# A change to a kernel

A Trainium2 kernel in raw Bass. Each change is traced through the code before it is run; then its result is given, and at the end why.

## The inputs

From the reference program:

~~~python
kernel_name = 'mk_decoder_postln_d1_seqx_r4_5cdad1'
~~~

The reference program's inputs, by name, type and shape:

~~~text
x: float32 [16, 256, 512]
ctx_2048: float32 [16, 256, 512]
L0_xattn_ssm_kernel: float32 [32, 512]
L0_xattn_D: float32 [32]
L0_ffn_router_w: float32 [16, 512]
L0_ffn_router_bias: float32 [16]
L0_ffn_Wu: float32 [16, 512, 256]
L0_ffn_Wg: float32 [16, 512, 256]
L0_ffn_Wd: float32 [16, 256, 512]
L0_ffn_Su: float32 [1, 512, 512]
L0_ffn_Sg: float32 [1, 512, 512]
L0_ffn_Sd: float32 [1, 512, 512]
~~~

## The kernel

This version passes the check below. Parts that the changes do not touch are left out, as marked.

~~~python
from contextlib import ExitStack
import concourse.bass as bass
import concourse.mybir as mybir
F32 = mybir.dt.float32
F32R = mybir.dt.float32r
I32 = mybir.dt.int32
U32 = mybir.dt.uint32
ALU = mybir.AluOpType
ACT = mybir.ActivationFunctionType
AX = mybir.AxisListType
P = 128
EPS = 1e-5
def wait(eng, sem, count):
    if not (isinstance(count, int) and count <= 0):
        eng.wait_ge(sem, count)
def hold(eng, sem, count, passed):
    wait(eng, sem, count)
    eng.sem_inc(passed, 1)
def pipelined(eng, n, ring, steps):
    for k in range(ring):
        for step, lag in steps:
            if k >= lag:
                step(k - lag, k - lag, 0)
    with eng.Fori(1, n // ring) as i:
        for k in range(ring):
            for step, lag in steps:
                step(i * ring + (k - lag), (k - lag) % ring, i + (k - lag) // ring)
    for k in range(max(lag for _, lag in steps)):
        for step, lag in steps:
            if lag > k:
                t = n + k - lag
                step(t, t % ring, t // ring)
def decoder_layer(nc, x, ctx, conv_kernel, conv_d, router_w, router_b, w_up, w_gate, w_down,
                  s_up, s_gate, s_down, out, phases=9):
    B, N, D = x.shape
    SEG, HD = 128, 32
    NSEG = B * N // SEG
    HALF = SEG // 2
    NC = D // P
    PAIRS = D // (2 * HD)
    SCALE = float(HD) ** -0.5
    H, L = conv_kernel.shape
    DH = N // H
    ND = DH // 2 + 1
    EXT = DH + DH // 2
    NT = B * N // P
    KW = L + P
    W = DH * B
    assert W == P
    assert DH == 8 and ND == 5
    KV_FAR, KV_MID, KV = 2 * W, 2 * W + W // 2, 4 * W + W // 2
    E, TOPK = router_w.shape[0], 2
    F = w_up.shape[2]
    FC = F // P
    FS = s_up.shape[2]
    SC = FS // P
    NX = NT * TOPK + E
    GT = 512 // P
    GROUPS = NT // GT
    WC = NC + FC
    ZP = 64
    ZR = NX * P // H // ZP
    x_rows = x.rearrange("b n d -> (b n) d")
    x1r = nc.dram_tensor("x1_reversed", (B * N, D), F32).ap()
    krev = nc.dram_tensor("kernel_reversed", (H, KW), F32)
    krev_rows = krev.ap()
    hankel = bass.AP(krev, 0, [[KW, H], [1, P], [1, L]])
    xg = nc.dram_tensor("sorted_rows", (NX * P, D), F32).ap()
    yg = nc.dram_tensor("sorted_results", (NX * P, D), F32).ap()
    with ExitStack() as scope:
        def sem(name):
            return scope.enter_context(nc.semaphore(name))
        def keep(name, shape, dt=F32):
            return scope.enter_context(nc.sbuf_tensor(name, shape, dt))
        ps = scope.enter_context(nc.psum_tensor("ps", [P, 8, 512], F32))
        ident = keep("ident", [P, P])
        x2 = keep("x2", [P, NT, D])
        n_st = keep("n_st", [P, 8, 6])
        n_mv = keep("n_mv", [P, 8, 2])
        n_ve = keep("n_ve", [P, 8])
        n_ln = keep("n_ln", [P, 8])
        n_y0 = keep("n_y0", [P, 8])
        n_t = keep("n_t", [P, 8, 2])
        n_rstd = keep("n_rstd", [P, 8])
        n_nb = keep("n_nb", [P, 8])
# ... lines 86 to 88 left out
        r_slot = keep("r_slot", [P, TOPK, NT], U32)
        r_w = keep("r_w", [P, TOPK, NT])
# ... lines 91 to 95 left out
        def sba(name, shape, dt=F32):
            return a_scope.enter_context(nc.sbuf_tensor(name, shape, dt))
        AR = 8
# ... lines 99 to 109 left out
        def sbc(name, shape, dt=F32):
            return c_scope.enter_context(nc.sbuf_tensor(name, shape, dt))
        CR = 8
# ... lines 113 to 123 left out
        c_zb = sbc("c_zb", [P, NC, ND - 2, W])
        zeros = sbc("zeros", [ZP, D])
        c_scope.close()
        m_scope = ExitStack()
        def sbm(name, shape, dt=F32):
            return m_scope.enter_context(nc.sbuf_tensor(name, shape, dt))
        m_sw = sbm("m_sw", [P, NC, 512])
        m_swh = sbm("m_swh", [P, 3, NC, 512], F32R)
        m_swl = sbm("m_swl", [P, 3, NC, 512], F32R)
        m_x = sbm("m_x", [P, GT, D])
# ... lines 134 to 144 left out
        r_iotat = sbm("r_iotat", [1, NX])
        r_tri = sbm("r_tri", [P, P])
        r_ones = sbm("r_ones", [P, NT * E])
        r_l, r_lb, r_q, r_o1, r_o2, r_m, r_pos, r_tot = (
            sbm(f"r_t{i}", [P, NT * E]) for i in range(8))
        r_cmp = r_q[0:1, :]
        r_s1, r_s2, r_s3 = (sbm(f"r_u{i}", [P, NT]) for i in range(3))
        r_e1, r_e2, r_e3, r_e4 = (sbm(f"r_e{i}", [P, E]) for i in range(4))
        r_ei = sbm("r_ei", [P, E], I32)
        m_scope.close()
        e_scope = ExitStack()
        def sbe(name, shape, dt=F32):
            return e_scope.enter_context(nc.sbuf_tensor(name, shape, dt))
        e_w = sbe("e_w", [P, 2, WC * 512])
        e_wh = sbe("e_wh", [P, 2 * WC * 512], F32R)
        e_wl = sbe("e_wl", [P, 2 * WC * 512], F32R)
        XR = 4
# ... lines 162 to 166 left out
        e_hTh = sbe("e_hTh", [P, 2, F], F32R)
        e_hTl = sbe("e_hTl", [P, 2, F], F32R)
        e_y = sbe("e_y", [P, XR, D])
        e_scope.close()
        o_scope = ExitStack()
        OR = 4
        o_g = o_scope.enter_context(nc.sbuf_tensor("o_g", [P, OR, TOPK, D], F32))
        o_s = o_scope.enter_context(nc.sbuf_tensor("o_s", [P, OR, D], F32))
        o_y = o_scope.enter_context(nc.sbuf_tensor("o_y", [P, OR, D], F32))
        o_scope.close()
        l_st, l_mv, l_ve = sem("stats_ready"), sem("moments_ready"), sem("variance_eps_ready")
        l_ln, l_y0, l_nt = sem("log_ready"), sem("rstd_guess_ready"), sem("newton_steps")
        l_nm = sem("norm_scales_ready")
        s_held = sem("lone_waits_passed")
        s_ident0, s_ident = sem("ident_zeroed"), sem("ident_made")
        s_parity = sem("parity_made")
        s_kin = sem("kernel_loaded")
        s_rev0, s_rev = sem("kernel_row_zeroed"), sem("kernel_row_reversed")
        s_revd = sem("kernel_row_with_d")
# ... lines 186 to 202 left out
        a_x1m = sem("a_x1_made")
        a_sto = [sem(f"a_x1_stored{u}") for u in range(4)]
        ck_in = [sem(f"context_loaded{u}") for u in range(4)]
        cg_in = [sem(f"c_g_loaded{u}") for u in range(4)]
        c_kTp, c_qTp = sem("c_kT_in_psum"), sem("c_qT_in_psum")
        c_kTs, c_qTs = sem("c_kT_copied"), sem("c_qT_copied")
        c_ghd, c_gld = sem("c_g_high_done"), sem("c_g_low_done")
# ... lines 210 to 216 left out
        r_in, r_bin = sem("r_weights_loaded"), sem("r_bias_loaded")
        r_con, r_con0 = sem("r_constants_made"), sem("r_ones_made")
        r_wT, r_wTh, r_wTl = sem("r_weightsT_in_psum"), sem("r_weightsT_high"), sem("r_weightsT_low")
        r_xs = sem("r_rows_staged")
        r_xT, r_xTh, r_xTl = sem("r_rowsT_in_psum"), sem("r_rowsT_high"), sem("r_rowsT_low")
        r_lg = sem("r_logits_ready")
        r_ch = sem("r_routing_steps")
        r_lc = sem("r_logits_copied")
        r_sh, r_ex = sem("r_logits_shifted"), sem("r_exp_done")
        r_mk, r_cn, r_cc = sem("r_mask_ready"), sem("r_counts_in_psum"), sem("r_counts_copied")
        r_sl, r_done = sem("r_slots_ready"), sem("r_tables_ready")
        r_sc = sem("sorted_rows_stored")
        m_win = sem("m_weights_loaded")
        m_wh, m_wl = sem("m_weights_high"), sem("m_weights_low")
        m_xs = sem("m_rows_staged")
        m_xT, m_xThd, m_xTld = sem("m_rowsT_in_psum"), sem("m_rowsT_high"), sem("m_rowsT_low")
        m_ug = sem("m_up_gate_ready")
        m_sd, m_hd = sem("m_silu_done"), sem("m_hidden_done")
        m_hh, m_hl = sem("m_hidden_high"), sem("m_hidden_low")
        m_y, m_ad = sem("m_result_ready"), sem("m_result_added")
        e_win = [sem(f"e_weights_loaded{u}") for u in range(2)]
        e_whd, e_wld = sem("e_weights_high"), sem("e_weights_low")
        e_xin = [sem(f"e_rows_loaded{u}") for u in range(XR)]
        e_xT, e_xThd, e_xTld = sem("e_rowsT_in_psum"), sem("e_rowsT_high"), sem("e_rowsT_low")
        e_ug, e_sd, e_hd = sem("e_up_gate_ready"), sem("e_silu_done"), sem("e_hidden_done")
# ... lines 242 to 244 left out
        o_in = [sem(f"o_gathered{u}") for u in range(OR)]
        o_a1, o_a2 = sem("o_first_expert_added"), sem("o_second_expert_added")
        o_ym = sem("o_rows_made")
        o_sto = [sem(f"o_stored{u}") for u in range(OR)]
        def barrier(name):
            s = sem(name)
            def meet(eng):
                eng.drain().then_inc(s, 1)
                eng.wait_ge(s, 5)
            return meet
# ... lines 255 to 259 left out
        def rows_of_head(dram_rows, h):
            return dram_rows.rearrange("(b h i) d -> h i b d", b=B, i=DH)[bass.ds(h, 1)].rearrange(
                "o i b d -> (o i) b d")
        @block.sync
        def _(sp):
            sp.dma_start(p_kern[:], conv_kernel).then_inc(s_kin, 16)
            sp.dma_start(p_d[:], conv_d.rearrange("(h o) -> h o", o=1)).then_inc(s_kin, 16)
            def halves(dram_rows, s):
                seg = dram_rows.rearrange("(s k two) d -> s two k d", k=HALF, two=2)[bass.ds(s, 1)]
                return [seg[:, p].rearrange("o k d -> (o k) d") for p in range(2)]
            def load(s, u, r):
                wait(sp, a_x1m, s - AR + 1)
                for p, rows in enumerate(halves(x_rows, s)):
                    sp.dma_start(a_x[p * HALF:(p + 1) * HALF, u, :], rows).then_inc(x_in[u], 16)
            def store(s, u, r):
                sp.wait_ge(a_x1m, s + 1)
                for p, rows in enumerate(halves(x1r, s)):
                    sp.dma_start(rows, a_x1[p * HALF:(p + 1) * HALF, u % 4, :]).then_inc(a_sto[u % 4], 16)
            pipelined(sp, NSEG, AR, [(load, 0), (store, 7)])
            sp.wait_ge(s_rev0, 1)
            sp.wait_ge(s_revd, 1)
            sp.dma_start(krev_rows, p_rev[:]).then_inc(s_krev, 16)
            sp.wait_ge(s_krev, 16)
            for u in range(4):
                sp.wait_ge(a_sto[u], 32 * NSEG // 4)
            after_attention(sp)
            def load_head(h, u, r):
                wait(sp, c_kTp, h - 3)
                sp.dma_start(c_k[:, u % 4, :],
                             rows_of_head(ctx.rearrange("b n d -> (b n) d"), h)).then_inc(ck_in[u % 4], 16)
                wait(sp, c_gld, h - 3)
                sp.dma_start(c_g[:, u % 4, :], hankel[bass.ds(h, 1)].rearrange("o m s -> (o m) s")
                             ).then_inc(cg_in[u % 4], 16)
                wait(sp, c_x2, h - CR + 1)
                sp.dma_start(c_xr[:, u, :], rows_of_head(x1r, h)).then_inc(x_in[u], 16)
                sp.dma_start(xg.rearrange("(h p r) d -> h p r d", h=H, p=ZP)[bass.ds(h, 1)].rearrange(
                    "o p r d -> (o p) r d"), zeros[:].unsqueeze(1).to_broadcast([ZP, ZR, D])).then_inc(s_fill, 16)
            sp.wait_ge(s_zero, 1)
            pipelined(sp, H, CR, [(load_head, 0)])
            sp.wait_ge(s_fill, 16 * H)
            after_conv(sp)
            sp.dma_start(r_rw[:], router_w).then_inc(r_in, 16)
            sp.dma_start(r_b[:], bass.AP(router_b.tensor, router_b.offset, [[0, P], [1, E]])).then_inc(r_bin, 16)
            for n, w in enumerate((s_up, s_gate, s_down)):
                wait(sp, m_wl, n)
                sp.dma_start(m_sw[:], w[0].rearrange("(c p) n -> p c n", p=P)).then_inc(m_win, 16)
            sp.wait_ge(r_sc, 16 * TOPK * NT)
            after_shared(sp)
            def load_sorted(t, u, r):
                wait(sp, e_xT, t - XR + 1)
                sp.dma_start(e_x[:, u], xg[bass.ds(t * P, P)]).then_inc(e_xin[u], 16)
            def store_sorted(t, u, r):
                sp.wait_ge(e_yc, t + 1)
                sp.dma_start(yg[bass.ds(t * P, P)], e_y[:, u]).then_inc(e_sto[u], 16)
            pipelined(sp, NX, XR, [(load_sorted, 0), (store_sorted, 3)])
            for u in range(XR):
                sp.wait_ge(e_sto[u], 16 * NX // XR)
            after_experts(sp)
            def store_out(h, u, r):
                sp.wait_ge(o_ym, h + 1)
                sp.dma_start(rows_of_head(out.rearrange("b n d -> (b n) d"), h), o_y[:, u]).then_inc(o_sto[u], 16)
            pipelined(sp, NT, OR, [(store_out, 0)])
            for u in range(OR):
                sp.wait_ge(o_sto[u], 16 * NT // OR)
        @block.tensor
        def _(pe):
            pe.wait_ge(s_ident, 1)
# ... lines 327 to 419 left out
                last = nc.tensor.transpose(ps[:, 6, c * E:(c + 1) * E], r_rw[:, c * P:(c + 1) * P], ident[0:E, 0:E])
            last.then_inc(r_wT, 1)
            def x2_T(t, u, r):
                pe.wait_ge(r_xs, t + 1)
                wait(pe, r_xTl, t - 1)
                for c in range(NC):
                    last = nc.tensor.transpose(ps[:, u % 2, c * P:(c + 1) * P], m_x[:, u, c * P:(c + 1) * P], ident[:])
                last.then_inc(r_xT, 1)
# ... lines 428 to 444 left out
            pe.wait_ge(r_cc, 2)
            pe.wait_ge(m_wl, 3)
            def group_T(g, u, r):
                pe.wait_ge(m_xs, g + 1)
                wait(pe, m_ug, g * SC)
                for j in range(GT):
                    wait(pe, m_xTld, g * GT + (j - 1))
                    for c in range(NC):
                        last = nc.tensor.transpose(ps[:, j % 2, c * P:(c + 1) * P],
                                                   m_x[:, j, c * P:(c + 1) * P], ident[:])
                    last.then_inc(m_xT, 1)
# ... lines 456 to 519 left out
        def _(act):
# ... lines 521 to 554 left out
            def copy_k(h, u, r):
                wait(act, c_kvd, h - 1)
                copy_T(0, c_kT, u, c_kTp, c_kTs, h)
            def copy_q(h, u, r):
                wait(act, c_z, (h - 1) * 4)
                copy_T(1, c_qT, u, c_qTp, c_qTs, h)
# ... lines 561 to 581 left out
            def router_high(t, u, r):
                act.wait_ge(r_xT, t + 1)
                wait(act, r_lg, t - 1)
                nc.scalar.activation(m_xTh[:, :, u % 2 * P:(u % 2 + 1) * P],
                                     ps[:, u % 2, :].rearrange("p (c t) -> p c t", c=NC), ACT.Copy).then_inc(r_xTh, 1)
            pipelined(act, NT, 4, [(router_high, 0)])
            act.wait_ge(r_lg, NT)
            nc.scalar.activation(r_l[:], ps[:, 7, :], ACT.Copy).then_inc(r_lc, 1)
            act.wait_ge(r_sh, 1)
            nc.scalar.activation(r_q[:], r_q[:], ACT.Exp).then_inc(r_ex, 1)
            for n in range(3):
                act.wait_ge(m_win, 16 * (n + 1))
                nc.scalar.activation(m_swh[:, n], m_sw[:], ACT.Copy).then_inc(m_wh, 1)
            act.preload_act_table(ACT.Silu)
            def group_high(g, u, r):
                for j in range(GT):
                    act.wait_ge(m_xT, g * GT + (j + 1))
                    nc.scalar.activation(m_xTh[:, :, j * P:(j + 1) * P],
                                         ps[:, j % 2, :].rearrange("p (c t) -> p c t", c=NC), ACT.Copy
                                         ).then_inc(m_xThd, 1)
# ... lines 602 to 622 left out
            def copy_result(t, u, r):
                act.wait_ge(e_yp, t + 1)
                wait(act, e_sto[u], r * 16)
                nc.scalar.activation(e_y[:, u], ps[:, 6 + u % 2, :], ACT.Copy).then_inc(e_yc, 1)
            pipelined(act, NX, XR, [(hidden_high, 2), (sorted_high, 0), (sorted_silu, 1), (copy_result, 2)])
            act.preload_act_table_set("natural_log_exp_and_others")
            after_experts(act)
            def o_guess(h, u, r):
                act.wait_ge(l_ve, NSEG + NT + h + 1)
                nc.scalar.activation(n_ln[:, u:u + 1], n_ve[:, u:u + 1], ACT.Ln).then_inc(l_ln, 1)
                act.wait_ge(l_ln, NSEG + NT + h + 1)
                nc.scalar.activation(n_y0[:, u:u + 1], n_ln[:, u:u + 1], ACT.Exp, scale=-0.5).then_inc(l_y0, 1)
            def o_normalise(h, u, r):
                act.wait_ge(l_nm, NSEG + NT + h + 1)
                wait(act, o_sto[u], r * 16)
                nc.scalar.activation(o_y[:, u], o_s[:, u], ACT.Identity,
                                     bias=n_nb[:, u:u + 1], scale=n_rstd[:, u:u + 1]).then_inc(o_ym, 1)
            pipelined(act, NT, OR, [(o_guess, 0), (o_normalise, 1)])
        @block.vector
        def _(dve):
            dve.wait_ge(s_ident, 1)
# ... lines 644 to 688 left out
                def query(channel, shift, count):
                    return bass.AP(q.tensor, q.offset + channel * B, [list(q.ap[0]), [shift * B, count], [1, W]])
# ... lines 691 to 730 left out
            def low(dst, bank, high):
                return nc.vector.tensor_tensor(dst, bank, high.bitcast(F32), ALU.subtract)
# ... lines 733 to 739 left out
            def step(ins):
                steps[0] += 1
                ins.then_inc(r_ch, 1)
                dve.wait_ge(r_ch, steps[0])
            def by_expert(t):
                return t.rearrange("p (t e) -> p t e", e=E)
            def over_experts(t):
                return t.unsqueeze(2).to_broadcast([P, NT, E])
            def over_tiles(t):
                return t.unsqueeze(1).to_broadcast([P, NT, E])
            l3, lb3, q3, o13, o23, pos3 = (by_expert(t[:]) for t in (r_l, r_lb, r_q, r_o1, r_o2, r_pos))
            V = nc.vector
            dve.wait_ge(r_lc, 1)
            dve.wait_ge(r_bin, 16)
            dve.wait_ge(r_con, 4)
            step(V.tensor_tensor(lb3, l3, over_tiles(r_b[:]), ALU.add))
            for o3, prior in ((o13, None), (o23, o13)):
                if prior is not None:
                    step(V.scalar_tensor_tensor(lb3, prior, -3e38, lb3, ALU.mult, ALU.add))
                step(V.tensor_reduce(r_s1[:], lb3, AX.X, ALU.max))
                step(V.tensor_tensor(q3, lb3, over_experts(r_s1[:]), ALU.is_equal))
                step(V.scalar_tensor_tensor(q3, q3, float(-E), over_tiles(r_iota[:]), ALU.mult, ALU.add))
                step(V.tensor_reduce(r_s1[:], q3, AX.X, ALU.min))
                step(V.tensor_tensor(o3, q3, over_experts(r_s1[:]), ALU.is_equal))
            V.tensor_tensor(r_m[:], r_o1[:], r_o2[:], ALU.add).then_inc(r_mk, 1)
            step(V.tensor_reduce(r_s1[:], l3, AX.X, ALU.max))
            V.tensor_tensor(q3, l3, over_experts(r_s1[:]), ALU.subtract).then_inc(r_sh, 1)
            dve.wait_ge(r_ex, 1)
            step(V.tensor_reduce(r_s1[:], q3, AX.X, ALU.add))
            step(V.reciprocal(r_s1[:], r_s1[:]))
            step(V.tensor_tensor(q3, q3, over_experts(r_s1[:]), ALU.mult))
            step(V.tensor_tensor(pos3, q3, o13, ALU.mult))
            step(V.tensor_reduce(r_s1[:], pos3, AX.X, ALU.add))
            step(V.tensor_tensor(pos3, q3, o23, ALU.mult))
            step(V.tensor_reduce(r_s2[:], pos3, AX.X, ALU.add))
            step(V.tensor_tensor(r_s3[:], r_s1[:], r_s2[:], ALU.add))
            step(V.reciprocal(r_s3[:], r_s3[:]))
            step(V.tensor_tensor(r_w[:, 0], r_s1[:], r_s3[:], ALU.mult))
            step(V.tensor_tensor(r_w[:, 1], r_s2[:], r_s3[:], ALU.mult))
            dve.wait_ge(r_cn, 2)
            V.tensor_copy(r_pos[:], ps[:, 5, :]).then_inc(r_cc, 1)
            tot = r_tot[:].rearrange("p (e t) -> p e t", e=E)
            V.tensor_copy(tot, ps[:, 6, :].rearrange("p (t e) -> p e t", e=E)).then_inc(r_cc, 1)
# ... lines 783 to 794 left out
            step(V.tensor_tensor(before, before, r_e3[:].unsqueeze(2).to_broadcast([P, E, NT]), ALU.add))
            step(V.tensor_tensor(pos3, pos3, before.rearrange("p e t -> p t e"), ALU.add))
            for k, o3 in enumerate((o13, o23)):
                step(V.tensor_tensor(q3, pos3, o3, ALU.mult))
                step(V.tensor_reduce(r_s1[:], q3, AX.X, ALU.add))
                last = V.tensor_copy(r_slot[:, k], r_s1[:])
                last.then_inc(r_sl, 1)
                dve.wait_ge(r_sl, k + 1)
            ne, nx = E - 1, NX // 4
            for part in range(4):
                cmp = r_cmp[:, 0:nx * ne].rearrange("p (t e) -> p t e", e=ne)
                ts = slice(part * nx, (part + 1) * nx)
                step(V.tensor_tensor(cmp, r_iotat[:, ts].unsqueeze(2).to_broadcast([1, nx, ne]),
                                     r_e2[0:1, 0:ne].unsqueeze(1).to_broadcast([1, nx, ne]), ALU.is_ge))
# ... lines 809 to 829 left out
            def add_shared(g, u, r):
                for j in range(GT):
                    dve.wait_ge(m_y, g * GT + (j + 1))
                    row = x2[:, bass.ds(g * GT + j, 1), :].rearrange("p o d -> p (o d)")
                    nc.vector.tensor_tensor(row, ps[:, 2 + j % 2, :], row, ALU.add).then_inc(m_ad, 1)
            dve.wait_ge(r_sc, 16 * TOPK * NT)
            pipelined(dve, GROUPS, 2, [(hidden, 1), (group_low, 0), (add_shared, 1)])
            after_shared(dve)
            def sorted_low(t, u, r):
                dve.wait_ge(e_xThd, t + 1)
                low(e_xTl[:, u % 2], ps[:, u % 2, :], e_xTh[:, u % 2]).then_inc(e_xTld, 1)
            def sorted_hidden(t, u, r):
# ... lines 842 to 847 left out
                low(e_hTl[:, u % 2], ps[:, 4 + u % 2, 0:F], e_hTh[:, u % 2]).then_inc(e_hTld, 1)
            pipelined(dve, NX, XR, [(hidden_low, 2), (sorted_low, 0), (sorted_hidden, 1)])
            after_experts(dve)
            def combine(h, u, r):
                dve.wait_ge(o_in[u], (r + 1) * 32)
                wait(dve, o_ym, h - 3)
                row = x2[:, bass.ds(h, 1), :].rearrange("p o d -> p (o d)")
                nc.vector.scalar_tensor_tensor(o_s[:, u], o_g[:, u, 0], r_w[:, 0, bass.ds(h, 1)], row,
                                               ALU.mult, ALU.add).then_inc(o_a1, 1)
                dve.wait_ge(o_a1, h + 1)
                nc.vector.scalar_tensor_tensor(o_s[:, u], o_g[:, u, 1], r_w[:, 1, bass.ds(h, 1)], o_s[:, u],
                                               ALU.mult, ALU.add).then_inc(o_a2, 1)
                dve.wait_ge(o_a2, h + 1)
                nc.vector.bn_stats(n_st[:, u], o_s[:, u]).then_inc(l_st, 1)
                hold(dve, l_st, NSEG + NT + h + 1, s_held)
                nc.vector.bn_aggr(n_mv[:, u], n_st[:, u]).then_inc(l_mv, 1)
                dve.wait_ge(l_mv, NSEG + NT + h + 1)
                nc.vector.tensor_scalar(n_ve[:, u:u + 1], n_mv[:, u, 1:2], EPS, None, ALU.add).then_inc(l_ve, 1)
            pipelined(dve, NT, OR, [(combine, 0)])
        @block.gpsimd
        def _(pool):
            nc.gpsimd.memset(ident[:], 0.0).then_inc(s_ident0, 1)
            pool.wait_ge(s_ident0, 1)
            nc.gpsimd.affine_select(out=ident[:], in_=ident[:], compare_op=ALU.not_equal, fill=1.0, base=0,
                                    pattern=[[-1, P]], channel_multiplier=1).then_inc(s_ident, 1)
            def spread_probs(s, u, r):
# ... lines 874 to 919 left out
            pool.wait_ge(r_con0, 1)
            nc.gpsimd.affine_select(out=r_tri[:], in_=r_tri[:], compare_op=ALU.is_gt, fill=0.0, base=0,
                                    pattern=[[1, P]], channel_multiplier=-1).then_inc(r_con, 1)
            def stage_row(t, u, r):
                hold(pool, r_xT, t - 3, s_held)
                nc.gpsimd.tensor_copy(m_x[:, u], x2[:, bass.ds(t, 1), :].rearrange("p o d -> p (o d)")
                                      ).then_inc(r_xs, 1)
            pipelined(pool, NT, 4, [(stage_row, 0)])
            for n in range(3):
                pool.wait_ge(m_wh, n + 1)
                nc.gpsimd.tensor_tensor(m_swl[:, n], m_sw[:], m_swh[:, n].bitcast(F32), ALU.subtract).then_inc(m_wl, 1)
            pool.wait_ge(r_sl, TOPK)
            for t in range(NT):
                for k in range(TOPK):
                    nc.gpsimd.indirect_dma_start(
                        out=xg, out_offset=bass.IndirectOffsetOnAxis(ap=r_slot[:, k, t:t + 1], axis=0),
                        in_=x2[:, t, :], in_offset=None).then_inc(r_sc, 16)
            def stage_group(g, u, r):
                hold(pool, m_xT, g * GT, s_held)
                nc.gpsimd.tensor_copy(m_x[:].rearrange("p j d -> p (j d)"),
                                      x2[:, bass.ds(g * GT, GT), :].rearrange("p j d -> p (j d)")).then_inc(m_xs, 1)
            pool.wait_ge(r_xT, NT)
            pipelined(pool, GROUPS, 2, [(stage_group, 0)])
            after_shared(pool)
            def load_weights(e, u, r):
                wait(pool, e_wld, e - 1)
                w = e_w[:, u].rearrange("p (c n) -> p c n", n=512)
                for lo, src in ((0, w_up), (F, w_gate)):
                    pool.dma_start(w[:, 0:NC, lo:lo + F],
                                   src[bass.ds(e, 1)].rearrange("o (c p) n -> p (o c) n", p=P)).then_inc(e_win[u], 16)
                pool.dma_start(w[:, NC:WC], w_down[bass.ds(e, 1)].rearrange("o (c p) n -> p (o c) n", p=P)
                               ).then_inc(e_win[u], 16)
            def split_weights(e, u, r):
                pool.wait_ge(e_win[u], (r + 1) * 48)
                end = pool.value_load(r_end[0:1, bass.ds(e, 1)], min_val=0, max_val=NX)
                hold(pool, e_yp, end, s_held)
                at = slice(u * WC * 512, (u + 1) * WC * 512)
                nc.gpsimd.tensor_copy(e_wh[:, at], e_w[:, u]).then_inc(e_whd, 1)
                pool.wait_ge(e_whd, e + 1)
                nc.gpsimd.tensor_tensor(e_wl[:, at], e_w[:, u], e_wh[:, at].bitcast(F32), ALU.subtract).then_inc(e_wld, 1)
            pool.wait_ge(r_done, 1)
            pipelined(pool, E, 2, [(load_weights, 0), (split_weights, 1)])
            after_experts(pool)
            def gather(t):
                if t >= OR:
                    pool.wait_ge(o_a2, t - OR + 1)
                for k in range(TOPK):
                    nc.gpsimd.indirect_dma_start(
                        out=o_g[:, t % OR, k, :], out_offset=None,
                        in_=yg, in_offset=bass.IndirectOffsetOnAxis(ap=r_slot[:, k, t:t + 1], axis=0)
                    ).then_inc(o_in[t % OR], 16)
            for t in range(NT + 2):
                if t < NT:
                    gather(t)
                if t >= 2:
                    newton((t - 2) % OR, NSEG + NT + t - 2)
_INS = ['x', 'ctx_2048', 'L0_xattn_ssm_kernel', 'L0_xattn_D', 'L0_ffn_router_w', 'L0_ffn_router_bias',
        'L0_ffn_Wu', 'L0_ffn_Wg', 'L0_ffn_Wd', 'L0_ffn_Su', 'L0_ffn_Sg', 'L0_ffn_Sd']
_OUT = ((16, 256, 512), 'float32')
def kernel(**inputs):
# ... lines 980 to 985 left out
    for name in _INS:
        a = _np.ascontiguousarray(inputs[name])
        arrays[f"in_{name}"] = a
        args.append(nc.dram_tensor(f"in_{name}", a.shape, _mybir.dt.from_np(a.dtype), kind="ExternalInput").ap())
    args.append(nc.dram_tensor("out_0", _OUT[0], _mybir.dt.from_np(_np.dtype(_OUT[1])), kind="ExternalOutput").ap())
# ... lines 991 to 994 left out
~~~

## The check

Each version is built for the chip and then run in the instruction-level simulator with its race detector on. The run must end, and the outputs must be finite and agree with the reference within bounds. A version can fail by a data race, a semaphore race, a deadlock, NaN or inf, wrong values, a read of memory that it has not written, or a refusal by the build. The simulator fills memory that was never written with NaN and refuses most reads of bytes that still belong to an earlier tile.

## Change 1, to the kernel above

~~~diff
--- before.py
+++ after.py
@@ -74,6 +74,7 @@
             return scope.enter_context(nc.sbuf_tensor(name, shape, dt))
         ps = scope.enter_context(nc.psum_tensor("ps", [P, 8, 512], F32))
         ident = keep("ident", [P, P])
+        one = keep("one", [P, 1])
         x2 = keep("x2", [P, NT, D])
         n_st = keep("n_st", [P, 8, 6])
         n_mv = keep("n_mv", [P, 8, 2])
@@ -124,6 +125,8 @@
         c_zb = sbc("c_zb", [P, NC, ND - 2, W])
         zeros = sbc("zeros", [ZP, D])
         c_scope.close()
+        x_scope = ExitStack()
+        r_l, r_q, r_o1, r_o2 = (x_scope.enter_context(nc.sbuf_tensor(f"r_v{i}", [P, NT * E], F32)) for i in range(4))
         m_scope = ExitStack()
         def sbm(name, shape, dt=F32):
             return m_scope.enter_context(nc.sbuf_tensor(name, shape, dt))
@@ -145,10 +148,8 @@
         r_iotat = sbm("r_iotat", [1, NX])
         r_tri = sbm("r_tri", [P, P])
         r_ones = sbm("r_ones", [P, NT * E])
-        r_l, r_lb, r_q, r_o1, r_o2, r_m, r_pos, r_tot = (
-            sbm(f"r_t{i}", [P, NT * E]) for i in range(8))
-        r_cmp = r_q[0:1, :]
-        r_s1, r_s2, r_s3 = (sbm(f"r_u{i}", [P, NT]) for i in range(3))
+        r_lb, r_m, r_pos, r_tot = (sbm(f"r_t{i}", [P, NT * E]) for i in range(4))
+        r_s0 = sbm("r_s0", [P, NT])
         r_e1, r_e2, r_e3, r_e4 = (sbm(f"r_e{i}", [P, E]) for i in range(4))
         r_ei = sbm("r_ei", [P, E], I32)
         m_scope.close()
@@ -167,19 +168,22 @@
         e_hTh = sbe("e_hTh", [P, 2, F], F32R)
         e_hTl = sbe("e_hTl", [P, 2, F], F32R)
         e_y = sbe("e_y", [P, XR, D])
+        r_t = sbe("r_t", [P, NT * E])
+        r_s1, r_s2, r_s3 = (sbe(f"r_u{i}", [P, NT]) for i in range(3))
         e_scope.close()
         o_scope = ExitStack()
-        OR = 4
+        OR, OG = 8, 4
         o_g = o_scope.enter_context(nc.sbuf_tensor("o_g", [P, OR, TOPK, D], F32))
         o_s = o_scope.enter_context(nc.sbuf_tensor("o_s", [P, OR, D], F32))
-        o_y = o_scope.enter_context(nc.sbuf_tensor("o_y", [P, OR, D], F32))
+        o_y = o_scope.enter_context(nc.sbuf_tensor("o_y", [P, OG, D], F32))
         o_scope.close()
+        x_scope.close()
         l_st, l_mv, l_ve = sem("stats_ready"), sem("moments_ready"), sem("variance_eps_ready")
         l_ln, l_y0, l_nt = sem("log_ready"), sem("rstd_guess_ready"), sem("newton_steps")
         l_nm = sem("norm_scales_ready")
         s_held = sem("lone_waits_passed")
         s_ident0, s_ident = sem("ident_zeroed"), sem("ident_made")
-        s_parity = sem("parity_made")
+        s_parity, s_one = sem("parity_made"), sem("one_made")
         s_kin = sem("kernel_loaded")
         s_rev0, s_rev = sem("kernel_row_zeroed"), sem("kernel_row_reversed")
         s_revd = sem("kernel_row_with_d")
@@ -203,6 +207,7 @@
         a_x1m = sem("a_x1_made")
         a_sto = [sem(f"a_x1_stored{u}") for u in range(4)]
         ck_in = [sem(f"context_loaded{u}") for u in range(4)]
+        X2_IN = H // 4 * 16
         cg_in = [sem(f"c_g_loaded{u}") for u in range(4)]
         c_kTp, c_qTp = sem("c_kT_in_psum"), sem("c_qT_in_psum")
         c_kTs, c_qTs = sem("c_kT_copied"), sem("c_qT_copied")
@@ -217,7 +222,6 @@
         r_in, r_bin = sem("r_weights_loaded"), sem("r_bias_loaded")
         r_con, r_con0 = sem("r_constants_made"), sem("r_ones_made")
         r_wT, r_wTh, r_wTl = sem("r_weightsT_in_psum"), sem("r_weightsT_high"), sem("r_weightsT_low")
-        r_xs = sem("r_rows_staged")
         r_xT, r_xTh, r_xTl = sem("r_rowsT_in_psum"), sem("r_rowsT_high"), sem("r_rowsT_low")
         r_lg = sem("r_logits_ready")
         r_ch = sem("r_routing_steps")
@@ -225,16 +229,17 @@
         r_sh, r_ex = sem("r_logits_shifted"), sem("r_exp_done")
         r_mk, r_cn, r_cc = sem("r_mask_ready"), sem("r_counts_in_psum"), sem("r_counts_copied")
         r_sl, r_done = sem("r_slots_ready"), sem("r_tables_ready")
-        r_sc = sem("sorted_rows_stored")
+        r_sc = [sem(f"rows_sorted{u}") for u in range(2)]
         m_win = sem("m_weights_loaded")
         m_wh, m_wl = sem("m_weights_high"), sem("m_weights_low")
-        m_xs = sem("m_rows_staged")
+        m_xs = sem("m_rows_at_hand")
         m_xT, m_xThd, m_xTld = sem("m_rowsT_in_psum"), sem("m_rowsT_high"), sem("m_rowsT_low")
         m_ug = sem("m_up_gate_ready")
         m_sd, m_hd = sem("m_silu_done"), sem("m_hidden_done")
         m_hh, m_hl = sem("m_hidden_high"), sem("m_hidden_low")
         m_y, m_ad = sem("m_result_ready"), sem("m_result_added")
         e_win = [sem(f"e_weights_loaded{u}") for u in range(2)]
+        e_first = sem("e_first_weights_split")
         e_whd, e_wld = sem("e_weights_high"), sem("e_weights_low")
         e_xin = [sem(f"e_rows_loaded{u}") for u in range(XR)]
         e_xT, e_xThd, e_xTld = sem("e_rowsT_in_psum"), sem("e_rowsT_high"), sem("e_rowsT_low")
@@ -245,7 +250,7 @@
         o_in = [sem(f"o_gathered{u}") for u in range(OR)]
         o_a1, o_a2 = sem("o_first_expert_added"), sem("o_second_expert_added")
         o_ym = sem("o_rows_made")
-        o_sto = [sem(f"o_stored{u}") for u in range(OR)]
+        o_sto = [sem(f"o_stored{u}") for u in range(OG)]
         def barrier(name):
             s = sem(name)
             def meet(eng):
@@ -300,10 +305,27 @@
             after_conv(sp)
             sp.dma_start(r_rw[:], router_w).then_inc(r_in, 16)
             sp.dma_start(r_b[:], bass.AP(router_b.tensor, router_b.offset, [[0, P], [1, E]])).then_inc(r_bin, 16)
-            for n, w in enumerate((s_up, s_gate, s_down)):
+            def load_shared(n, w):
                 wait(sp, m_wl, n)
                 sp.dma_start(m_sw[:], w[0].rearrange("(c p) n -> p c n", p=P)).then_inc(m_win, 16)
-            sp.wait_ge(r_sc, 16 * TOPK * NT)
+            def stage_rows(t, u, r):
+                wait(sp, r_xT, t - 3)
+                sp.dma_start(m_x[:, u], x2[:, bass.ds(t, 1), :].rearrange("p o d -> p (o d)")
+                             ).then_inc(ck_in[u], 16)
+            def stage_group(g, u, r):
+                wait(sp, m_xT, g * GT)
+                sp.dma_start(m_x[:].rearrange("p j d -> p (j d)"),
+                             x2[:, bass.ds(g * GT, GT), :].rearrange("p j d -> p (j d)")).then_inc(m_xs, 16)
+            load_shared(0, s_up)
+            pipelined(sp, NT, 4, [(stage_rows, 0)])
+            load_shared(1, s_gate)
+            sp.wait_ge(r_xT, NT)
+            stage_group(0, 0, 0)
+            load_shared(2, s_down)
+            with sp.Fori(1, GROUPS) as g:
+                stage_group(g, 0, 0)
+            for u in range(2):
+                sp.wait_ge(r_sc[u], 16 * TOPK * NT // 2)
             after_shared(sp)
             def load_sorted(t, u, r):
                 wait(sp, e_xT, t - XR + 1)
@@ -318,9 +340,9 @@
             def store_out(h, u, r):
                 sp.wait_ge(o_ym, h + 1)
                 sp.dma_start(rows_of_head(out.rearrange("b n d -> (b n) d"), h), o_y[:, u]).then_inc(o_sto[u], 16)
-            pipelined(sp, NT, OR, [(store_out, 0)])
-            for u in range(OR):
-                sp.wait_ge(o_sto[u], 16 * NT // OR)
+            pipelined(sp, NT, OG, [(store_out, 0)])
+            for u in range(OG):
+                sp.wait_ge(o_sto[u], 16 * NT // OG)
         @block.tensor
         def _(pe):
             pe.wait_ge(s_ident, 1)
@@ -420,7 +442,7 @@
                 last = nc.tensor.transpose(ps[:, 6, c * E:(c + 1) * E], r_rw[:, c * P:(c + 1) * P], ident[0:E, 0:E])
             last.then_inc(r_wT, 1)
             def x2_T(t, u, r):
-                pe.wait_ge(r_xs, t + 1)
+                pe.wait_ge(ck_in[u], X2_IN + (r + 1) * 16)
                 wait(pe, r_xTl, t - 1)
                 for c in range(NC):
                     last = nc.tensor.transpose(ps[:, u % 2, c * P:(c + 1) * P], m_x[:, u, c * P:(c + 1) * P], ident[:])
@@ -445,7 +467,7 @@
             pe.wait_ge(r_cc, 2)
             pe.wait_ge(m_wl, 3)
             def group_T(g, u, r):
-                pe.wait_ge(m_xs, g + 1)
+                pe.wait_ge(m_xs, (g + 1) * 16)
                 wait(pe, m_ug, g * SC)
                 for j in range(GT):
                     wait(pe, m_xTld, g * GT + (j - 1))
@@ -585,13 +607,16 @@
                 nc.scalar.activation(m_xTh[:, :, u % 2 * P:(u % 2 + 1) * P],
                                      ps[:, u % 2, :].rearrange("p (c t) -> p c t", c=NC), ACT.Copy).then_inc(r_xTh, 1)
             pipelined(act, NT, 4, [(router_high, 0)])
+            def shared_high(n):
+                act.wait_ge(m_win, 16 * (n + 1))
+                nc.scalar.activation(m_swh[:, n], m_sw[:], ACT.Copy).then_inc(m_wh, 1)
+            shared_high(0)
             act.wait_ge(r_lg, NT)
             nc.scalar.activation(r_l[:], ps[:, 7, :], ACT.Copy).then_inc(r_lc, 1)
+            shared_high(1)
             act.wait_ge(r_sh, 1)
             nc.scalar.activation(r_q[:], r_q[:], ACT.Exp).then_inc(r_ex, 1)
-            for n in range(3):
-                act.wait_ge(m_win, 16 * (n + 1))
-                nc.scalar.activation(m_swh[:, n], m_sw[:], ACT.Copy).then_inc(m_wh, 1)
+            shared_high(2)
             act.preload_act_table(ACT.Silu)
             def group_high(g, u, r):
                 for j in range(GT):
@@ -624,20 +649,25 @@
                 act.wait_ge(e_yp, t + 1)
                 wait(act, e_sto[u], r * 16)
                 nc.scalar.activation(e_y[:, u], ps[:, 6 + u % 2, :], ACT.Copy).then_inc(e_yc, 1)
+            act.wait_ge(e_win[0], 48)
+            nc.scalar.activation(e_wh[:, 0:WC * 512], e_w[:, 0], ACT.Copy).then_inc(e_first, 1)
             pipelined(act, NX, XR, [(hidden_high, 2), (sorted_high, 0), (sorted_silu, 1), (copy_result, 2)])
             act.preload_act_table_set("natural_log_exp_and_others")
             after_experts(act)
-            def o_guess(h, u, r):
-                act.wait_ge(l_ve, NSEG + NT + h + 1)
-                nc.scalar.activation(n_ln[:, u:u + 1], n_ve[:, u:u + 1], ACT.Ln).then_inc(l_ln, 1)
-                act.wait_ge(l_ln, NSEG + NT + h + 1)
-                nc.scalar.activation(n_y0[:, u:u + 1], n_ln[:, u:u + 1], ACT.Exp, scale=-0.5).then_inc(l_y0, 1)
-            def o_normalise(h, u, r):
-                act.wait_ge(l_nm, NSEG + NT + h + 1)
-                wait(act, o_sto[u], r * 16)
-                nc.scalar.activation(o_y[:, u], o_s[:, u], ACT.Identity,
-                                     bias=n_nb[:, u:u + 1], scale=n_rstd[:, u:u + 1]).then_inc(o_ym, 1)
-            pipelined(act, NT, OR, [(o_guess, 0), (o_normalise, 1)])
+            def o_guess(g, u, r):
+                act.wait_ge(l_ve, NSEG + NT + g + 1)
+                at = slice(u * OG, (u + 1) * OG)
+                nc.scalar.activation(n_ln[:, at], n_ve[:, at], ACT.Ln).then_inc(l_ln, 1)
+                act.wait_ge(l_ln, NSEG + NT + g + 1)
+                nc.scalar.activation(n_y0[:, at], n_ln[:, at], ACT.Exp, scale=-0.5).then_inc(l_y0, 1)
+            def o_normalise(g, u, r):
+                act.wait_ge(l_nm, NSEG + NT + g + 1)
+                for j in range(OG):
+                    v = u * OG + j
+                    wait(act, o_sto[j], g * 16)
+                    nc.scalar.activation(o_y[:, j], o_s[:, v], ACT.Identity,
+                                         bias=n_nb[:, v:v + 1], scale=n_rstd[:, v:v + 1]).then_inc(o_ym, 1)
+            pipelined(act, NT // OG, 2, [(o_guess, 0), (o_normalise, 1)])
         @block.vector
         def _(dve):
             dve.wait_ge(s_ident, 1)
@@ -747,7 +777,7 @@
                 return t.unsqueeze(2).to_broadcast([P, NT, E])
             def over_tiles(t):
                 return t.unsqueeze(1).to_broadcast([P, NT, E])
-            l3, lb3, q3, o13, o23, pos3 = (by_expert(t[:]) for t in (r_l, r_lb, r_q, r_o1, r_o2, r_pos))
+            l3, lb3, q3, o13, o23, pos3, t3 = (by_expert(t[:]) for t in (r_l, r_lb, r_q, r_o1, r_o2, r_pos, r_t))
             V = nc.vector
             dve.wait_ge(r_lc, 1)
             dve.wait_ge(r_bin, 16)
@@ -756,26 +786,14 @@
             for o3, prior in ((o13, None), (o23, o13)):
                 if prior is not None:
                     step(V.scalar_tensor_tensor(lb3, prior, -3e38, lb3, ALU.mult, ALU.add))
-                step(V.tensor_reduce(r_s1[:], lb3, AX.X, ALU.max))
-                step(V.tensor_tensor(q3, lb3, over_experts(r_s1[:]), ALU.is_equal))
+                step(V.tensor_reduce(r_s0[:], lb3, AX.X, ALU.max))
+                step(V.tensor_tensor(q3, lb3, over_experts(r_s0[:]), ALU.is_equal))
                 step(V.scalar_tensor_tensor(q3, q3, float(-E), over_tiles(r_iota[:]), ALU.mult, ALU.add))
-                step(V.tensor_reduce(r_s1[:], q3, AX.X, ALU.min))
-                step(V.tensor_tensor(o3, q3, over_experts(r_s1[:]), ALU.is_equal))
+                step(V.tensor_reduce(r_s0[:], q3, AX.X, ALU.min))
+                step(V.tensor_tensor(o3, q3, over_experts(r_s0[:]), ALU.is_equal))
             V.tensor_tensor(r_m[:], r_o1[:], r_o2[:], ALU.add).then_inc(r_mk, 1)
-            step(V.tensor_reduce(r_s1[:], l3, AX.X, ALU.max))
-            V.tensor_tensor(q3, l3, over_experts(r_s1[:]), ALU.subtract).then_inc(r_sh, 1)
-            dve.wait_ge(r_ex, 1)
-            step(V.tensor_reduce(r_s1[:], q3, AX.X, ALU.add))
-            step(V.reciprocal(r_s1[:], r_s1[:]))
-            step(V.tensor_tensor(q3, q3, over_experts(r_s1[:]), ALU.mult))
-            step(V.tensor_tensor(pos3, q3, o13, ALU.mult))
-            step(V.tensor_reduce(r_s1[:], pos3, AX.X, ALU.add))
-            step(V.tensor_tensor(pos3, q3, o23, ALU.mult))
-            step(V.tensor_reduce(r_s2[:], pos3, AX.X, ALU.add))
-            step(V.tensor_tensor(r_s3[:], r_s1[:], r_s2[:], ALU.add))
-            step(V.reciprocal(r_s3[:], r_s3[:]))
-            step(V.tensor_tensor(r_w[:, 0], r_s1[:], r_s3[:], ALU.mult))
-            step(V.tensor_tensor(r_w[:, 1], r_s2[:], r_s3[:], ALU.mult))
+            step(V.tensor_reduce(r_s0[:], l3, AX.X, ALU.max))
+            V.tensor_tensor(q3, l3, over_experts(r_s0[:]), ALU.subtract).then_inc(r_sh, 1)
             dve.wait_ge(r_cn, 2)
             V.tensor_copy(r_pos[:], ps[:, 5, :]).then_inc(r_cc, 1)
             tot = r_tot[:].rearrange("p (e t) -> p e t", e=E)
@@ -795,14 +813,14 @@
             step(V.tensor_tensor(before, before, r_e3[:].unsqueeze(2).to_broadcast([P, E, NT]), ALU.add))
             step(V.tensor_tensor(pos3, pos3, before.rearrange("p e t -> p t e"), ALU.add))
             for k, o3 in enumerate((o13, o23)):
-                step(V.tensor_tensor(q3, pos3, o3, ALU.mult))
-                step(V.tensor_reduce(r_s1[:], q3, AX.X, ALU.add))
-                last = V.tensor_copy(r_slot[:, k], r_s1[:])
+                step(V.tensor_tensor(lb3, pos3, o3, ALU.mult))
+                step(V.tensor_reduce(r_s0[:], lb3, AX.X, ALU.add))
+                last = V.tensor_copy(r_slot[:, k], r_s0[:])
                 last.then_inc(r_sl, 1)
                 dve.wait_ge(r_sl, k + 1)
             ne, nx = E - 1, NX // 4
             for part in range(4):
-                cmp = r_cmp[:, 0:nx * ne].rearrange("p (t e) -> p t e", e=ne)
+                cmp = r_lb[0:1, 0:nx * ne].rearrange("p (t e) -> p t e", e=ne)
                 ts = slice(part * nx, (part + 1) * nx)
                 step(V.tensor_tensor(cmp, r_iotat[:, ts].unsqueeze(2).to_broadcast([1, nx, ne]),
                                      r_e2[0:1, 0:ne].unsqueeze(1).to_broadcast([1, nx, ne]), ALU.is_ge))
@@ -830,11 +848,27 @@
             def add_shared(g, u, r):
                 for j in range(GT):
                     dve.wait_ge(m_y, g * GT + (j + 1))
+                    if j == 0:
+                        dve.wait_ge(r_sc[u], (r + 1) * 16 * TOPK * GT)
                     row = x2[:, bass.ds(g * GT + j, 1), :].rearrange("p o d -> p (o d)")
                     nc.vector.tensor_tensor(row, ps[:, 2 + j % 2, :], row, ALU.add).then_inc(m_ad, 1)
-            dve.wait_ge(r_sc, 16 * TOPK * NT)
             pipelined(dve, GROUPS, 2, [(hidden, 1), (group_low, 0), (add_shared, 1)])
             after_shared(dve)
+            dve.wait_ge(r_ex, 1)
+            step(V.tensor_reduce(r_s1[:], q3, AX.X, ALU.add))
+            step(V.reciprocal(r_s1[:], r_s1[:]))
+            step(V.tensor_tensor(q3, q3, over_experts(r_s1[:]), ALU.mult))
+            step(V.tensor_tensor(t3, q3, o13, ALU.mult))
+            step(V.tensor_reduce(r_s1[:], t3, AX.X, ALU.add))
+            step(V.tensor_tensor(t3, q3, o23, ALU.mult))
+            step(V.tensor_reduce(r_s2[:], t3, AX.X, ALU.add))
+            step(V.tensor_tensor(r_s3[:], r_s1[:], r_s2[:], ALU.add))
+            step(V.reciprocal(r_s3[:], r_s3[:]))
+            step(V.tensor_tensor(r_w[:, 0], r_s1[:], r_s3[:], ALU.mult))
+            step(V.tensor_tensor(r_w[:, 1], r_s2[:], r_s3[:], ALU.mult))
+            dve.wait_ge(e_first, 1)
+            first = slice(0, WC * 512)
+            low(e_wl[:, first], e_w[:, 0], e_wh[:, first]).then_inc(e_first, 1)
             def sorted_low(t, u, r):
                 dve.wait_ge(e_xThd, t + 1)
                 low(e_xTl[:, u % 2], ps[:, u % 2, :], e_xTh[:, u % 2]).then_inc(e_xTld, 1)
@@ -848,25 +882,31 @@
                 low(e_hTl[:, u % 2], ps[:, 4 + u % 2, 0:F], e_hTh[:, u % 2]).then_inc(e_hTld, 1)
             pipelined(dve, NX, XR, [(hidden_low, 2), (sorted_low, 0), (sorted_hidden, 1)])
             after_experts(dve)
-            def combine(h, u, r):
-                dve.wait_ge(o_in[u], (r + 1) * 32)
-                wait(dve, o_ym, h - 3)
-                row = x2[:, bass.ds(h, 1), :].rearrange("p o d -> p (o d)")
-                nc.vector.scalar_tensor_tensor(o_s[:, u], o_g[:, u, 0], r_w[:, 0, bass.ds(h, 1)], row,
-                                               ALU.mult, ALU.add).then_inc(o_a1, 1)
-                dve.wait_ge(o_a1, h + 1)
-                nc.vector.scalar_tensor_tensor(o_s[:, u], o_g[:, u, 1], r_w[:, 1, bass.ds(h, 1)], o_s[:, u],
-                                               ALU.mult, ALU.add).then_inc(o_a2, 1)
-                dve.wait_ge(o_a2, h + 1)
-                nc.vector.bn_stats(n_st[:, u], o_s[:, u]).then_inc(l_st, 1)
-                hold(dve, l_st, NSEG + NT + h + 1, s_held)
-                nc.vector.bn_aggr(n_mv[:, u], n_st[:, u]).then_inc(l_mv, 1)
-                dve.wait_ge(l_mv, NSEG + NT + h + 1)
-                nc.vector.tensor_scalar(n_ve[:, u:u + 1], n_mv[:, u, 1:2], EPS, None, ALU.add).then_inc(l_ve, 1)
-            pipelined(dve, NT, OR, [(combine, 0)])
+            def combine(g, u, r):
+                wait(dve, l_nm, NSEG + NT + g - 1)
+                wait(dve, o_ym, (g - 1) * OG)
+                for j in range(OG):
+                    v = u * OG + j
+                    t = g * OG + j
+                    dve.wait_ge(o_in[v], (r + 1) * 32)
+                    row = x2[:, bass.ds(t, 1), :].rearrange("p o d -> p (o d)")
+                    nc.vector.scalar_tensor_tensor(o_s[:, v], o_g[:, v, 0], r_w[:, 0, bass.ds(t, 1)], row,
+                                                   ALU.mult, ALU.add).then_inc(o_a1, 1)
+                    dve.wait_ge(o_a1, t + 1)
+                    nc.vector.scalar_tensor_tensor(o_s[:, v], o_g[:, v, 1], r_w[:, 1, bass.ds(t, 1)], o_s[:, v],
+                                                   ALU.mult, ALU.add).then_inc(o_a2, 1)
+                    dve.wait_ge(o_a2, t + 1)
+                    nc.vector.bn_stats(n_st[:, v], o_s[:, v]).then_inc(l_st, 1)
+                    hold(dve, l_st, NSEG + NT + t + 1, s_held)
+                    nc.vector.bn_aggr(n_mv[:, v], n_st[:, v]).then_inc(l_mv, 1)
+                dve.wait_ge(l_mv, NSEG + NT + (g + 1) * OG)
+                at = slice(u * OG, (u + 1) * OG)
+                nc.vector.tensor_scalar(n_ve[:, at], n_mv[:, at, 1], EPS, None, ALU.add).then_inc(l_ve, 1)
+            pipelined(dve, NT // OG, 2, [(combine, 0)])
         @block.gpsimd
         def _(pool):
             nc.gpsimd.memset(ident[:], 0.0).then_inc(s_ident0, 1)
+            nc.gpsimd.memset(one[:], 1.0).then_inc(s_one, 1)
             pool.wait_ge(s_ident0, 1)
             nc.gpsimd.affine_select(out=ident[:], in_=ident[:], compare_op=ALU.not_equal, fill=1.0, base=0,
                                     pattern=[[-1, P]], channel_multiplier=1).then_inc(s_ident, 1)
@@ -920,26 +960,18 @@
             pool.wait_ge(r_con0, 1)
             nc.gpsimd.affine_select(out=r_tri[:], in_=r_tri[:], compare_op=ALU.is_gt, fill=0.0, base=0,
                                     pattern=[[1, P]], channel_multiplier=-1).then_inc(r_con, 1)
-            def stage_row(t, u, r):
-                hold(pool, r_xT, t - 3, s_held)
-                nc.gpsimd.tensor_copy(m_x[:, u], x2[:, bass.ds(t, 1), :].rearrange("p o d -> p (o d)")
-                                      ).then_inc(r_xs, 1)
-            pipelined(pool, NT, 4, [(stage_row, 0)])
             for n in range(3):
                 pool.wait_ge(m_wh, n + 1)
                 nc.gpsimd.tensor_tensor(m_swl[:, n], m_sw[:], m_swh[:, n].bitcast(F32), ALU.subtract).then_inc(m_wl, 1)
             pool.wait_ge(r_sl, TOPK)
-            for t in range(NT):
-                for k in range(TOPK):
-                    nc.gpsimd.indirect_dma_start(
-                        out=xg, out_offset=bass.IndirectOffsetOnAxis(ap=r_slot[:, k, t:t + 1], axis=0),
-                        in_=x2[:, t, :], in_offset=None).then_inc(r_sc, 16)
-            def stage_group(g, u, r):
-                hold(pool, m_xT, g * GT, s_held)
-                nc.gpsimd.tensor_copy(m_x[:].rearrange("p j d -> p (j d)"),
-                                      x2[:, bass.ds(g * GT, GT), :].rearrange("p j d -> p (j d)")).then_inc(m_xs, 1)
-            pool.wait_ge(r_xT, NT)
-            pipelined(pool, GROUPS, 2, [(stage_group, 0)])
+            for g in range(GROUPS):
+                if g >= 2:
+                    pool.wait_ge(r_sc[g % 2], g // 2 * 16 * TOPK * GT)
+                for t in range(g * GT, (g + 1) * GT):
+                    for k in range(TOPK):
+                        nc.gpsimd.indirect_dma_start(
+                            out=xg, out_offset=bass.IndirectOffsetOnAxis(ap=r_slot[:, k, t:t + 1], axis=0),
+                            in_=x2[:, t, :], in_offset=None).then_inc(r_sc[g % 2], 16)
             after_shared(pool)
             def load_weights(e, u, r):
                 wait(pool, e_wld, e - 1)
@@ -954,11 +986,22 @@
                 end = pool.value_load(r_end[0:1, bass.ds(e, 1)], min_val=0, max_val=NX)
                 hold(pool, e_yp, end, s_held)
                 at = slice(u * WC * 512, (u + 1) * WC * 512)
-                nc.gpsimd.tensor_copy(e_wh[:, at], e_w[:, u]).then_inc(e_whd, 1)
+                nc.gpsimd.tensor_tensor(e_wh[:, at], e_w[:, u], one[:].to_broadcast([P, WC * 512]), ALU.mult
+                                        ).then_inc(e_whd, 1)
                 pool.wait_ge(e_whd, e + 1)
                 nc.gpsimd.tensor_tensor(e_wl[:, at], e_w[:, u], e_wh[:, at].bitcast(F32), ALU.subtract).then_inc(e_wld, 1)
             pool.wait_ge(r_done, 1)
-            pipelined(pool, E, 2, [(load_weights, 0), (split_weights, 1)])
+            pool.wait_ge(s_one, 1)
+            load_weights(0, 0, 0)
+            load_weights(1, 1, 0)
+            pool.wait_ge(e_first, 2)
+            pool.sem_inc(e_whd, 1)
+            pool.sem_inc(e_wld, 1)
+            split_weights(1, 1, 0)
+            with pool.Fori(1, E // 2) as i:
+                for u in range(2):
+                    load_weights(i * 2 + u, u, i)
+                    split_weights(i * 2 + u, u, i)
             after_experts(pool)
             def gather(t):
                 if t >= OR:
@@ -968,11 +1011,26 @@
                         out=o_g[:, t % OR, k, :], out_offset=None,
                         in_=yg, in_offset=bass.IndirectOffsetOnAxis(ap=r_slot[:, k, t:t + 1], axis=0)
                     ).then_inc(o_in[t % OR], 16)
-            for t in range(NT + 2):
-                if t < NT:
-                    gather(t)
-                if t >= 2:
-                    newton((t - 2) % OR, NSEG + NT + t - 2)
+            def newton_group(g):
+                at = slice(g % 2 * OG, (g % 2 + 1) * OG)
+                y0, ve, y1, y2 = n_y0[:, at], n_ve[:, at], n_t[:, at, 0], n_t[:, at, 1]
+                done = [(NSEG + NT) * 3 + g * 5]
+                def step(ins):
+                    done[0] += 1
+                    ins.then_inc(l_nt, 1)
+                    pool.wait_ge(l_nt, done[0])
+                pool.wait_ge(l_y0, NSEG + NT + g + 1)
+                step(nc.gpsimd.tensor_tensor(y1, y0, y0, ALU.mult))
+                step(nc.gpsimd.tensor_tensor(y1, y1, ve, ALU.mult))
+                step(nc.gpsimd.tensor_scalar(y2, y1, -0.5, 1.5, ALU.mult, ALU.add))
+                step(nc.gpsimd.tensor_tensor(n_rstd[:, at], y2, y0, ALU.mult))
+                step(nc.gpsimd.tensor_tensor(y1, n_mv[:, at, 0], n_rstd[:, at], ALU.mult))
+                nc.gpsimd.tensor_scalar(n_nb[:, at], y1, -1.0, None, ALU.mult).then_inc(l_nm, 1)
+            for t in range(NT):
+                gather(t)
+                if t % OG == 2 and t > OG:
+                    newton_group(t // OG - 1)
+            newton_group(NT // OG - 1)
 _INS = ['x', 'ctx_2048', 'L0_xattn_ssm_kernel', 'L0_xattn_D', 'L0_ffn_router_w', 'L0_ffn_router_bias',
         'L0_ffn_Wu', 'L0_ffn_Wg', 'L0_ffn_Wd', 'L0_ffn_Su', 'L0_ffn_Sg', 'L0_ffn_Sd']
 _OUT = ((16, 256, 512), 'float32')
~~~

### Trace

**1. The hunks, in order.**
- `one` [P,1] is added in the outer scope.
- `x_scope` holds `r_l, r_q, r_o1, r_o2` across the m, e and o scopes. `r_lb, r_m, r_pos, r_tot` stay in m, where `r_s0` is added; `r_s1..3` go to e, where `r_t` is added; `r_cmp` is gone.
- `OR` becomes 8 and `OG=4`; `o_y` and `o_sto` have 4 slots.
- Semaphores: `s_one`, `r_sc` as two, `e_first`, and the base count `X2_IN`; `r_xs` is gone.
- SP stages `m_x` by DMA and interleaves the shared weight loads. PE waits are renumbered.
- ACT interleaves `shared_high`, splits expert 0's high part, and runs `o_guess`/`o_normalise` per group of 4.
- DVE uses `r_s0`/`lb3`, delays the softmax weights, waits `r_sc[u]`, makes expert 0's low part and combines per group.
- Pool drops its staging, groups the scatters, multiplies by `one`, has a new expert loop and `newton_group`.

**2. Sizes.** B=16, N=256, D=512 give NT=32. `by_expert` over a 512-column bank gives E=16, so NX=80. DH=8 gives H=32, and NC=4. `lo+F` filling 512 columns gives F=256, FC=2, WC=6. GT=4 and GROUPS=8.

**3. Space.** The x scope takes 8 KiB, the amount m gives up. e gains `r_t` at 2 KiB and three 128-byte rows. The o scope is 32+16+8=56 KiB, below e's 72 KiB of weights alone. Scopes close in stack order, e, o, then x. No total can be formed from the printed lines, but the growth is small.

**4. Row staging.** Does `ck_in[u]` start from the right number? `load_head` adds 16 to `ck_in[u % 4]` for 32 heads, so 8 × 16 = 128 = `X2_IN`. Tile 0 needs 144; tile 5 (u=1, r=1) needs 160; tile 31 (u=3, r=7) needs 256, which is 128+128. Slot reuse: tile 4 waits `r_xT` ≥ 1, and that transpose itself waited for the slot's earlier DMA, so two DMAs never share one semaphore in flight. The Trainium skill's DMA page warns of exactly such sharing, and the chain avoids it.

**5. Group staging.** Group 0 follows `sp.wait_ge(r_xT, NT)`, so every router read of `m_x` is over. Group g waits `m_xT` ≥ 4g, so all transposes of group g-1 are done; these had waited `m_xs` ≥ 16g. PE's `(g + 1) * 16` matches one DMA per group, the last being 128.

**6. Shared weights: is there a cycle?** SP loads weight 0, stages rows, then waits `m_wl` ≥ 1. ACT runs `router_high`, then `shared_high(0)`; Pool answers with `m_wl`=1. ACT waits `r_lg`, makes `r_lc`, then takes weight 1. SP waits `m_wl` ≥ 2, which needs only that. Weight 2 needs `r_sh`, which DVE gives after `r_lc`, before any wait on `r_cn`. PE reaches `m_wl` ≥ 3 after `r_cc`. No edge points back. `m_sw` is reloaded only after Pool's subtract, which follows ACT's read.

**7. Softmax values kept for later.** After `r_sh`, ACT writes `r_q` in place. Slot steps now write `lb3`, and the compare uses `r_lb[0:1, 0:300]` of 512 columns, so nothing printed touches `q3` until `dve.wait_ge(r_ex, 1)`. `r_o1`, `r_o2`, `r_q` live in x, so e buffers do not overlay them. `r_t` and `r_s1..3` overlay m, but their first write is after `after_shared(dve)`. `t3` is written before both reductions. Lines 783-794 and 809-829 are unseen; whether they name `r_s1` or `r_cmp` cannot be judged.

**8. Scatter against add.** A group issues 8 DMAs, 128 counts. Pool waits `r_sc[0]` ≥ 128 before group 2 and `r_sc[1]` ≥ 384 before group 7 (7//2=3). Thus 128 can be met only by group 0 in full. DVE for group g waits `(g//2 + 1) * 128`: group 0 at 128, group 5 at 384, group 7 at 512. The lag-1 mapping gives u = g%2 and r = g//2. The j=0 wait covers all four rows. The SP copy of those rows finished before PE could make `m_y`. SP's final wait is 512 on each semaphore, ahead of the barrier, so `xg` is complete before expert loads.

**9. Expert 0 weights.** ACT waits `e_win[0]` ≥ 48, the three loads, and copies [P,3072] to `e_wh`. DVE waits `e_first` ≥ 1 and writes `e_wl`; Pool waits 2, then raises `e_whd` and `e_wld`. The sequencer increment is not a completion signal in general, by the Trainium skill's PSUM page, but here the wait for completed ACT and DVE work precedes it. `split_weights(1, 1, 0)` waits `e_whd` ≥ 2: one from each source.

**10. Expert loop.** Expert 2 loads slot 0 after `e_wld` ≥ 1, when both readers are done; its split waits 96. Expert 3 loads after `e_wld` ≥ 2. Expert 15 has i=7, r=7, needs 384 = 8 × 48. Overwriting `e_wh` is still held by `hold(pool, e_yp, end, s_held)`. The `one` operand is SBUF, memset, awaited through `s_one`, and a step-0 broadcast to 3072 matches the shape. Multiplying by 1.0 keeps the value, and the F32R output is the dtype Pool's subtract already writes.

**11. Combine.** For t=4g+j, v=t%8 and r=t//8, so `o_in[v]` ≥ 32(r+1) matches two gathers per tile. Group 0 waits `l_nm` ≥ 63, already 64. Group 2 waits 65 and `o_ym` ≥ 4: Newton 0 and normalise 0 complete, freeing `n_mv`, `n_ve`, `o_s`. Group 7 waits 70 and 24. `l_mv` ≥ 64+4(g+1) covers all four aggregates. `n_mv[:, at, 1]` is [P,4], like `n_ve[:, at]`.

**12. Norm buffers.** Can `newton_group(2)` overwrite `n_rstd` while normalise 0 reads it? It follows `l_y0`, which follows `l_ve` of group 2, which follows DVE's `o_ym` ≥ 4. Closed. `n_y0` follows the same chain. Each Pool group makes 5 `l_nt` counts; the base `(NSEG + NT) * 3` depends on `newton`, left out, so its 3 cannot be verified.

**13. Tail order.** `o_y[:, j]` waits `o_sto[j]` ≥ 16g, exactly its g earlier stores. Pool runs Newton 0 at t=6, 1 at t=10, 6 at t=30, 7 last. Gather 16 needs `o_a2` ≥ 9, from group 2, which needs Newton 0 and normalise 0; the latter sits behind guess 1, needing gathers 4 to 7. All are earlier. Final stores: 8 × 16 = 128.

**14. Weighing.** No printed line yields a fault. The riskiest new access is DVE's in-place add to `x2` while scatters are in flight, closed by `dve.wait_ge(r_sc[u], (r + 1) * 16 * TOPK * GT)` and Pool's per-parity wait. What remains open is the unseen `newton` count and the unseen routing lines. The forecast is a pass.

Verdict before the run: it passes the check (chance of passing: 81 in 100).

### Result

The version passed the check.

## Why change 1 passed

A near version failed with a semaphore race:

~~~text
SemaphoreRace: Pool (I-9798) increments semaphore 207:e_weights_low from 1 to 2 and is not ordered after PE (I-4522)'s wait for it >= 1, which can be met by DVE (I-8360) (incremented it to 1) and also by this update: on hardware the wait may pass after either.
~~~

From that version to this one:

~~~diff
--- before.py
+++ after.py
@@ -240,4 +240,5 @@
         m_y, m_ad = sem("m_result_ready"), sem("m_result_added")
         e_win = [sem(f"e_weights_loaded{u}") for u in range(2)]
+        e_first = sem("e_first_weights_split")
         e_whd, e_wld = sem("e_weights_high"), sem("e_weights_low")
         e_xin = [sem(f"e_rows_loaded{u}") for u in range(XR)]
@@ -650,5 +651,5 @@
                 nc.scalar.activation(e_y[:, u], ps[:, 6 + u % 2, :], ACT.Copy).then_inc(e_yc, 1)
             act.wait_ge(e_win[0], 48)
-            nc.scalar.activation(e_wh[:, 0:WC * 512], e_w[:, 0], ACT.Copy).then_inc(e_whd, 1)
+            nc.scalar.activation(e_wh[:, 0:WC * 512], e_w[:, 0], ACT.Copy).then_inc(e_first, 1)
             pipelined(act, NX, XR, [(hidden_high, 2), (sorted_high, 0), (sorted_silu, 1), (copy_result, 2)])
             act.preload_act_table_set("natural_log_exp_and_others")
@@ -866,7 +867,7 @@
             step(V.tensor_tensor(r_w[:, 0], r_s1[:], r_s3[:], ALU.mult))
             step(V.tensor_tensor(r_w[:, 1], r_s2[:], r_s3[:], ALU.mult))
-            dve.wait_ge(e_whd, 1)
+            dve.wait_ge(e_first, 1)
             first = slice(0, WC * 512)
-            low(e_wl[:, first], e_w[:, 0], e_wh[:, first]).then_inc(e_wld, 1)
+            low(e_wl[:, first], e_w[:, 0], e_wh[:, first]).then_inc(e_first, 1)
             def sorted_low(t, u, r):
                 dve.wait_ge(e_xThd, t + 1)
@@ -994,5 +995,7 @@
             load_weights(0, 0, 0)
             load_weights(1, 1, 0)
-            pool.wait_ge(e_whd, 1)
+            pool.wait_ge(e_first, 2)
+            pool.sem_inc(e_whd, 1)
+            pool.sem_inc(e_wld, 1)
             split_weights(1, 1, 0)
             with pool.Fori(1, E // 2) as i:
~~~

The easiest place to break was the hand-over of expert 0's split weights, now made by ACT and DVE while Pool splits the others. In the near version DVE's `low(e_wl[:, first], ...)` raised `e_wld` to 1 and Pool's later split raised it to 2. Pool waited only `e_whd` ≥ 1, which is ACT's part. The message says PE's wait for `e_weights_low` >= 1 could then be met by DVE (I-8360) or by Pool (I-9798). In the second case expert 0's `e_wl` is possibly unwritten when that wait passes.

In this version ACT and DVE count on `e_first`. `pool.wait_ge(e_first, 2)` holds Pool until both are done. Only then do `pool.sem_inc(e_whd, 1)` and `pool.sem_inc(e_wld, 1)` publish the first count. In the printed code every increment of `e_wld` is now Pool's, and Pool starts expert 1's split after both parts of expert 0 are complete.

The rule comes from the message: a wait must not be open to a second, unordered update. The same change is made to `e_whd`, which the message does not name. In the near version Pool's first increment of it already came after `pool.wait_ge(e_whd, 1)`, so it was ordered after ACT's. How far Pool's increment could run ahead on a chip is not run.

The trace in hindsight. The forecast was right. Step 9 decided it: Pool waits for `e_first` at 2 before raising both counters. It did not ask whether PE's wait could be met by two engines, which is the fault in the near run, so its reason is incomplete. Its "one from each source" does not say that both increments are Pool's.

Step 3 is false in "the amount m gives up": x takes 8,192 bytes per partition, while m gives up four 2,048-byte tiles and, net, two 128-byte rows, 8,448 bytes.

Steps 7, 12 and 14 leaned on left-out lines. The pass settles the base `(NSEG + NT) * 3` and the names in the unseen routing lines. It also settles space, for which step 3 formed no total. Step 11's "already 64" also rested on the left-out `newton`.

To carry over. When a change moves one trip of a counted loop to another engine, check each semaphore of that loop for increments from two engines that a lower wait could confuse. Here the moved work counts on its own semaphore and the usual engine publishes it after waiting.
